# A change to a kernel

A Trainium2 kernel in Tile for eight cores. Each change is traced through the code before it is run; then its result is given, and at the end why.

## The inputs

From the reference program:

~~~python
kernel_name = 'mk_adj_resnorm_d2_adj_64_8d294f'
def setup_float32(seed: int = 0):
    np.random.seed(seed)
    _w = jnp.asarray
    def _rec_inputs():
        import jax
        import jax.numpy as jnp
        _gk = jax.random.key(0)
        x = -0.006082 + 1.001 * jax.random.normal(jax.random.fold_in(_gk, 1), (128, 128, 64), jnp.float32)
        _a = jax.random.bernoulli(jax.random.fold_in(_gk, 2), 0.03125, (128, 128, 128))
        _a = jnp.logical_or(_a, jnp.swapaxes(_a, -1, -2))
        _a = jnp.logical_or(_a, jnp.eye(128, dtype=bool))
        _af = _a.astype(jnp.float32)
        _af = _af * jax.random.uniform(jax.random.fold_in(_gk, 3), (128, 128, 128), jnp.float32, 0.05, 4.42607)
        adj = _af
        return x, adj
    x, adj = _rec_inputs()
    def _L0_gnn_setup():
        import jax, jax.numpy as jnp
        import numpy as np
        key = jax.random.key(0)
        ks = jax.random.split(key, 6)
        B, N, F, H, O = (2, 512, 64, 192, 64)
        x = jax.random.normal(ks[0], (B, N, F), dtype=jnp.float32)
        adj = jax.random.normal(ks[1], (B, N, N), dtype=jnp.float32)
        W1 = jax.random.normal(ks[2], (2 * F, H), dtype=jnp.float32) * (1.0 / np.sqrt(2 * F))
        b1 = jax.random.normal(ks[3], (H,), dtype=jnp.float32) * 0.02
        W2 = jax.random.normal(ks[4], (H, O), dtype=jnp.float32) * (1.0 / np.sqrt(H))
        b2 = jax.random.normal(ks[5], (O,), dtype=jnp.float32) * 0.02
        return {'x': x, 'adj': adj, 'W1': W1, 'b1': b1, 'W2': W2, 'b2': b2}
    _L0_gnn_all = _L0_gnn_setup()
    _L0_gnn_in = {k: v for k, v in _L0_gnn_all.items() if k in ('W1', 'b1', 'W2', 'b2', )}
    del _L0_gnn_all
    def _L1_gnn_setup():
        import jax, jax.numpy as jnp
        import numpy as np
        key = jax.random.key(0)
        ks = jax.random.split(key, 8)
        B, N, D, H, O = (4, 4096, 64, 128, 64)
        feat = jax.random.normal(ks[0], (B, N, D), dtype=jnp.float32)
        adj = jax.random.uniform(ks[1], (B, N, N), dtype=jnp.float32)
        def lin(k, fan_in, fan_out):
            k1, k2 = jax.random.split(k)
            bound = 1.0 / np.sqrt(fan_in)
            W = jax.random.uniform(k1, (fan_in, fan_out), minval=-bound, maxval=bound, dtype=jnp.float32)
            b = jax.random.uniform(k2, (fan_out,), minval=-bound, maxval=bound, dtype=jnp.float32)
            return (W, b)
        W1, b1 = lin(ks[2], D, H)
        W2, b2 = lin(ks[3], H, H)
        W3, b3 = lin(ks[4], H, O)
        return {'feat': feat, 'adj': adj, 'W1': W1, 'b1': b1, 'W2': W2, 'b2': b2, 'W3': W3, 'b3': b3}
    _L1_gnn_all = _L1_gnn_setup()
    _L1_gnn_in = {k: v for k, v in _L1_gnn_all.items() if k in ('W1', 'b1', 'W2', 'b2', 'W3', 'b3', )}
    del _L1_gnn_all
    return {
        "x": x,
        "adj": adj,
        "L0_gnn_W1": _L0_gnn_in["W1"],
        "L0_gnn_b1": _L0_gnn_in["b1"],
        "L0_gnn_W2": _L0_gnn_in["W2"],
        "L0_gnn_b2": _L0_gnn_in["b2"],
        "L1_gnn_W1": _L1_gnn_in["W1"],
        "L1_gnn_b1": _L1_gnn_in["b1"],
        "L1_gnn_W2": _L1_gnn_in["W2"],
        "L1_gnn_b2": _L1_gnn_in["b2"],
        "L1_gnn_W3": _L1_gnn_in["W3"],
        "L1_gnn_b3": _L1_gnn_in["b3"],
    }
def setup_inputs():
    return {k: jnp.asarray(v).astype(jnp.bfloat16) for k, v in setup_float32(0).items()}
~~~

## The kernel

This version passes the check below.

~~~python
import numpy as np
import ml_dtypes
from contextlib import ExitStack
from concourse import mybir
import concourse.bass as bass
from concourse.libnrt import PhysicalAddress, get_dma_mask_from_physical
from concourse.libnrt_rust import logical_to_physical_core_id
BF = mybir.dt.bfloat16
F32 = mybir.dt.float32
OP = mybir.AluOpType
ACTF = mybir.ActivationFunctionType
ENG = mybir.EngineType
NB = 16
N = 128
F = 64
H = 192
EPS = 1e-5
BIG = 8192.0
BLOCKS = [
    [(1, 128, 0, 0, 0, 0), (2, 128, 0, 0, 0, 0), (3, 128, 0, 0, 0, 0), (4, 128, 0, 0, 0, 0)],
    [(5, 128, 24, 4, 25, 2), (6, 128, 23, 4, 26, 2), (7, 126, 22, 4, 0, 0), (10, 82, 19, 6, 0, 0)],
    [(8, 114, 21, 4, 0, 0), (9, 100, 20, 6, 0, 0), (11, 64, 18, 8, 0, 0), (12, 48, 17, 10, 0, 0),
     (13, 36, 16, 14, 0, 0), (14, 26, 15, 18, 0, 0)],
]
VL = 18
VR = 2
EXT = VL + N + VR
BANKW = [sum(m + l + r for (_, m, _, l, _, r) in blk) for blk in BLOCKS]
BANKO = [0, BANKW[0], BANKW[0] + BANKW[1]]
E = sum(BANKW)
NMAX = 4
def _blocks():
    res = []
    for bi, blk in enumerate(BLOCKS):
        off = 0
        for (d, m, dl, l, dr, r) in blk:
            res.append((bi, off, d, m, dl, l, dr, r))
            off += m + l + r
    return res
ALL = _blocks()
def _cnt():
    c = np.zeros(N, np.float32)
    for (_, _, d, m, dl, l, dr, r) in ALL:
        c[:m] += 1
        c[:l] += 1
        c[:r] += 1
    return c
def input_shard_spec():
    C = ("core_a", "core_b", "hbm")
    return {"x": (C, None, None), "adj": (C, None, None)}
def kernel(tc, ins, outs):
    nc = tc.nc
    x, adj, out = ins["x"], ins["adj"], outs[0]
    V, S, G = nc.vector, nc.scalar, nc.gpsimd
    class Tensor:
        clock = 0.0
        def matmul(self, out, lhsT, rhs, **kw):
            n = 1
            for d in rhs.shape[1:]:
                n *= d
            self.clock += max(n, 48) / 1.95 * out.shape[0] / N
            nc.tensor.matmul(out, lhsT=lhsT, rhs=rhs, **kw)
    PE = Tensor()
    ii = np.arange(N)
    ident = np.eye(N)
    up = np.triu(np.ones((N, N)), 1) - BIG * np.eye(N)
    tcmp = np.where(ii[:, None] < ii[None, :], 0.5, -0.5)
    ones = np.ones((N, N))
    iext = np.concatenate([np.arange(VL)[::-1], np.arange(N), np.arange(VR)])
    iext = np.repeat(iext[None, :], N, 0)
    sel = np.zeros((N, N))
    selb = np.zeros((N, N))
    for p in range(N):
        sel[p % 64, p] = 1
        sel[64 + p % 64, p] = 1
        selb[64 + p % 64, p] = -1
    cen = np.kron(np.eye(2), np.eye(F) - np.ones((F, F)) / F)
    cb = np.concatenate([ones, -ones, tcmp, up, iext, ident, cen, sel, selb], 1).astype(ml_dtypes.bfloat16)
    NCB = cb.shape[1]
    cb_d = nc.inline_tensor(cb, name="cb")
    cf_d = nc.inline_tensor(np.stack([ii, np.full(N, BIG + 1), _cnt(), np.full(N, -0.5)], 1).astype(np.float32), name="cf")
    with ExitStack() as st:
        cp = st.enter_context(tc.sbuf_pool(name="const", bufs=1))
        big = st.enter_context(tc.sbuf_pool(name="big", bufs=1))
        wk = st.enter_context(tc.sbuf_pool(name="wk", bufs=2))
        rp = st.enter_context(tc.sbuf_pool(name="rp", bufs=6))
        zp = st.enter_context(tc.psum_pool(name="zp", bufs=4))
        pp = st.enter_context(tc.psum_pool(name="pp", bufs=3))
        yp = st.enter_context(tc.psum_pool(name="yp", bufs=1))
        adjT = big.tile([N, NB, N], BF, name="adjT")
        xz = big.tile([N, NB // 2, 2, 2, F], BF, name="xz")
        cbt = cp.tile([N, NCB], BF, name="cbt")
        cft = cp.tile([N, 4], F32, name="cft")
        w1t = cp.tile([N, H], BF, name="w1t")
        def load_adjT(g):
            nc.sync.dma_start_transpose(
                out=adjT[:, 4 * g:4 * g + 4, :].rearrange("p b j -> p (b j)"),
                in_=adj[4 * g:4 * g + 4].rearrange("b j k -> (b j) k"))
        WA = cp.tile([N, 3, N], BF, name="WA")
        WB = cp.tile([N, 2 * H + 2 * F], BF, name="WB")
        W2A = cp.tile([N, F], BF, name="W2A")
        W2B = cp.tile([N, N], BF, name="W2B")
        b1c = cp.tile([N, 2], BF, name="b1c")
        b2b = cp.tile([N, F], BF, name="b2b")
        G1z = cp.tile([N, 2, N], BF, name="G1z")
        G2 = cp.tile([N, N], BF, name="G2")
        G3 = cp.tile([N, F], BF, name="G3")
        gb = cp.tile([N, 2], BF, name="gb")
        g3b = cp.tile([N, F], BF, name="g3b")
        w2 = ins["L0_gnn_W2"]
        b1 = ins["L0_gnn_b1"]
        C0 = 4 * N + EXT
        G.memset(WA[:], 0.0)
        G.memset(WB[:], 0.0)
        G.memset(W2B[:], 0.0)
        G.memset(G1z[:], 0.0)
        V.memset(xz[:, :, 0, 1, :], 0.0)
        V.memset(xz[:, :, 1, 0, :], 0.0)
        xv = x.rearrange("(p h) j f -> h j p f", h=2)
        xtv = x.rearrange("(p h) j f -> h p j f", h=2)
        load_adjT(0)
        nc.scalar.dma_start(out=cbt[:, 0:C0], in_=cb_d[:, 0:C0])
        nc.sync.dma_start(out=w1t[:], in_=ins["L0_gnn_W1"][:, :])
        nc.scalar.dma_start(out=cbt[:, C0:], in_=cb_d[:, C0:])
        nc.scalar.dma_start(out=cft[:], in_=cf_d[:, :])
        for h in range(2):
            nc.sync.dma_start(out=xz[:, :, h, h, :], in_=xv[h])
        nc.scalar.dma_start(out=W2A[:], in_=w2[0:128, :])
        nc.scalar.dma_start(out=b1c[:, 0:1], in_=b1[0:128].rearrange("(p o) -> p o", o=1))
        for h in range(2):
            hs = slice(64 * h, 64 * h + 64)
            nc.scalar.dma_start(out=b1c[hs, 1:2], in_=b1[128:192].rearrange("(p o) -> p o", o=1))
        load_adjT(1)
        load_adjT(2)
        load_adjT(3)
        for h in range(2):
            hs = slice(64 * h, 64 * h + 64)
            G.dma_start(out=W2B[hs, hs], in_=w2[128:192, :])
        G.dma_start(out=b2b[:], in_=ins["L0_gnn_b2"].rearrange("(o f) -> o f", o=1).broadcast_to([N, F]))
        for h in range(2):
            G.dma_start(out=G1z[64 * h:64 * h + 64, h, :], in_=ins["L1_gnn_W1"][:, :])
        G.dma_start(out=G2[:], in_=ins["L1_gnn_W2"][:, :])
        G.dma_start(out=G3[:], in_=ins["L1_gnn_W3"][:, :])
        G.dma_start(out=gb[:, 0:1], in_=ins["L1_gnn_b1"].rearrange("(p o) -> p o", o=1))
        G.dma_start(out=gb[:, 1:2], in_=ins["L1_gnn_b2"].rearrange("(p o) -> p o", o=1))
        G.dma_start(out=g3b[:], in_=ins["L1_gnn_b3"].rearrange("(o f) -> o f", o=1).broadcast_to([N, F]))
        def cslice(i):
            return cbt[:, i * N:(i + 1) * N]
        ONE, NEG, TC, U_ = [cslice(i) for i in range(4)]
        IE = cbt[:, 4 * N:C0]
        I_, CEN, SEL, SELB = [cbt[:, C0 + i * N:C0 + (i + 1) * N] for i in range(4)]
        pbig = cft[:, 1:2]
        cntc = cft[:, 2:3]
        halfc = cft[:, 3:4]
        b1f = cp.tile([N, 2], F32, name="b1f")
        gbf = cp.tile([N, 2], F32, name="gbf")
        cst = cp.tile([N, 5, 6], F32, name="cst")
        cmv = cp.tile([N, 5, 2], F32, name="cmv")
        ncen = [0]
        def center(src, rows, name):
            i = ncen[0]
            ncen[0] += 1
            dst = cp.tile([N, F], BF, name=name)
            V.bn_stats(cst[rows, i, :], src)
            V.bn_aggr(cmv[rows, i, :], cst[rows, i, :])
            V.tensor_scalar(dst[rows, :], src, cmv[rows, i, 0:1], None, OP.subtract)
            return dst
        mT = big.tile([N, NB, N], BF, name="mT")
        Pm = big.tile([N, NB, EXT], BF, name="Pm")
        PmT = big.tile([N, NB, N], BF, name="PmT")
        R = big.tile([N, NB, EXT], BF, name="R")
        Sg = big.tile([N, NB, E], BF, name="Sg")
        xsT = big.tile([N, NB // 2, EXT], BF, name="xsT")
        xT = big.tile([N, NB // 2, N], BF, name="xT")
        Pk = big.tile([N, NB // 2, 2 * H + 2 * F], BF, name="Pk")
        AT = big.tile([N, NB // 2, 3, N], BF, name="AT")
        M4 = big.tile([N, NB, N], BF, name="M4")
        Bw = big.tile([N, NB, F], BF, name="Bw")
        x1 = big.tile([N, NB, F], BF, name="x1")
        fin = big.tile([N, 4, 256], BF, name="fin")
        def ps():
            return pp.tile([N, 512], F32, name="pst", tag="pp")
        def flat(ap):
            return ap.rearrange("p a b -> p (a b)")
        WT = cp.tile([N, 2, N], BF, name="WT")
        def weights():
            w = ps()
            PE.matmul(w[:, 0:H], lhsT=SEL, rhs=w1t[:], start=True, stop=True, skip_group_check=True)
            PE.matmul(w[:, H:2 * H], lhsT=SELB, rhs=w1t[:], start=False, stop=True, skip_group_check=True)
            wt = ps()
            PE.matmul(wt[:, 0:N], lhsT=w1t[:, 0:128], rhs=SELB, start=True, stop=True, skip_group_check=True)
            PE.matmul(wt[0:64, N:2 * N], lhsT=w1t[:, 128:192], rhs=SELB, start=False, stop=True, skip_group_check=True)
            S.copy(WT[:, 0, :], wt[:, 0:N])
            S.copy(WT[0:64, 1, :], wt[0:64, N:2 * N])
            for h in range(2):
                hs = slice(64 * h, 64 * h + 64)
                S.copy(WB[hs, h * H:h * H + H], w[hs, H:2 * H])
                V.tensor_copy(WA[hs, h, :], w[hs, 0:128])
                V.tensor_copy(WA[hs, 2, hs], w[hs, 128:192])
            yield
            v = ps()
            PE.matmul(v[:, 0:F], lhsT=WT[:, 0, :], rhs=W2A[:], start=True, stop=False, skip_group_check=True)
            PE.matmul(v[:, 0:F], lhsT=WT[0:64, 1, :], rhs=W2B[0:64, 0:64], start=False, stop=True, skip_group_check=True)
            for h in range(2):
                hs = slice(64 * h, 64 * h + 64)
                S.copy(WB[hs, 2 * H + h * F:2 * H + h * F + F], v[hs, 0:F])
            yield
        cens = {}
        def center_weights():
            cens["W2A"] = center(W2A[:], slice(0, N), "W2Ac")
            cens["W2B"] = W2Bc = cp.tile([N, N], BF, name="W2Bc")
            G.memset(W2Bc[:], 0.0)
            for h in range(2):
                hs = slice(64 * h, 64 * h + 64)
                V.bn_stats(cst[hs, 4, :], W2B[hs, hs])
                V.bn_aggr(cmv[hs, 4, :], cst[hs, 4, :])
                V.tensor_scalar(W2Bc[hs, hs], W2B[hs, hs], cmv[hs, 4, 0:1], None, OP.subtract)
            yield
            cens["b2b"] = center(b2b[:], slice(0, N), "b2c")
            cens["G3"] = center(G3[:], slice(0, N), "G3c")
            cens["g3b"] = center(g3b[:], slice(0, N), "g3c")
            V.tensor_copy(gbf[:], gb[:])
            yield
        def sgen(bs, small, banks):
            for (bi, off, d, m, dl, l, dr, r) in ALL:
                if bi not in banks:
                    continue
                o = BANKO[bi] + off
                V.tensor_scalar(Sg[:, bs, o + l:o + l + m], R[:, bs, VL:VL + m], float(d), None, OP.is_equal)
                if l:
                    small.tensor_scalar(Sg[:, bs, o:o + l], R[:, bs, VL - l:VL], float(dl), None, OP.is_equal)
                if r:
                    small.tensor_scalar(Sg[:, bs, o + l + m:o + l + m + r], R[:, bs, VL + N:VL + N + r], float(dr), None, OP.is_equal)
        def prep(b0, nb, small):
            npair = nb // 2
            p0 = b0 // 2
            bs = slice(b0, b0 + nb)
            D = ps()
            PE.matmul(D[:, 0:nb * N], lhsT=ONE, rhs=flat(mT[:, bs, :]), start=True, stop=False)
            for b in range(nb):
                PE.matmul(D[:, b * N:(b + 1) * N], lhsT=mT[:, b0 + b, :], rhs=NEG, start=False, stop=(b == nb - 1))
            comp = wk.tile([N, 4, N], BF, name="comp")
            V.tensor_tensor(comp[:, 0:nb, :], D[:, 0:nb * N].rearrange("p (b j) -> p b j", b=nb), TC[:, None, :].broadcast_to([N, nb, N]), OP.is_lt)
            rn = ps()
            for b in range(nb):
                PE.matmul(rn[:, b * N:(b + 1) * N], lhsT=mT[:, b0 + b, :], rhs=U_, start=True, stop=True, skip_group_check=True)
            Rn = wk.tile([N, 4, N], BF, name="Rn")
            S.activation(flat(Rn[:])[:, 0:nb * N], rn[:, 0:nb * N], ACTF.Identity, bias=pbig)
            yield 1600
            pc = ps()
            for b in range(nb):
                PE.matmul(pc[:, b:b + 1], lhsT=comp[:, b, :], rhs=ONE[:, 0:1], start=True, stop=True, skip_group_check=True)
                PE.matmul(pc[:, nb + b:nb + b + 1], lhsT=mT[:, b0 + b, :], rhs=ONE[:, 0:1], start=True, stop=True, skip_group_check=True)
            posc = wk.tile([N, 8], F32, name="posc")
            V.tensor_copy(posc[:, 0:2 * nb], pc[:, 0:2 * nb])
            degc = wk.tile([N, 4], BF, name="degc")
            for b in range(nb):
                V.tensor_scalar(Pm[:, b0 + b, :], IE, posc[:, b:b + 1], None, OP.is_equal)
            G.tensor_copy(degc[:, 0:nb], posc[:, nb:2 * nb])
            yield 1500
            for q in range(npair):
                rk = ps()
                for b in range(2):
                    PE.matmul(rk[:, b * EXT:(b + 1) * EXT], lhsT=Rn[:, 2 * q + b, :], rhs=Pm[:, b0 + 2 * q + b, :],
                              start=True, stop=True, skip_group_check=True)
                S.copy(flat(R[:, b0 + 2 * q:b0 + 2 * q + 2, :]), rk[:, 0:2 * EXT])
                yield 500
            sgen(bs, small, (0,))
            yield 700
            sgen(bs, small, (1,))
            yield 700
            sgen(bs, small, (2,))
            V.tensor_scalar(M4[:, bs, :], R[:, bs, VL:VL + N], float(NMAX), None, OP.is_le)
            yield 700
            t1 = ps()
            for q in range(npair):
                for h in range(2):
                    PE.matmul(t1[:, q * N:(q + 1) * N], lhsT=xz[:, p0 + q, h, :, :].rearrange("p c f -> p (c f)"), rhs=I_,
                              start=(h == 0), stop=(h == 1), skip_group_check=True)
            S.copy(flat(xT[:, p0:p0 + npair, :]), t1[:, 0:npair * N])
            t2 = ps()
            for q in range(npair):
                for h in range(2):
                    PE.matmul(t2[:, q * EXT:(q + 1) * EXT], lhsT=xz[:, p0 + q, h, :, :].rearrange("p c f -> p (c f)"),
                              rhs=Pm[:, b0 + 2 * q + h, :], start=(h == 0), stop=(h == 1), skip_group_check=True)
            S.copy(flat(xsT[:, p0:p0 + npair, :]), t2[:, 0:npair * EXT])
            yield 1000
            for q in range(npair):
                t3 = ps()
                PE.matmul(t3[:], lhsT=xT[:, p0 + q, :], rhs=WB[:], start=True, stop=True)
                S.copy(Pk[:, p0 + q, :], t3[:])
                t4 = ps()
                for u in range(3):
                    PE.matmul(t4[:, u * N:(u + 1) * N], lhsT=WA[:, u, :], rhs=xsT[:, p0 + q, VL:VL + N], start=True, stop=True, skip_group_check=True)
                S.activation(flat(AT[:, p0 + q, 0:2, :]), t4[:, 0:2 * N], ACTF.Identity, bias=b1f[:, 0:1])
                S.activation(AT[:, p0 + q, 2, :], t4[:, 2 * N:3 * N], ACTF.Identity, bias=b1f[:, 1:2])
                yield 600
            atr = wk.tile([N, 2, 3, N], BF, name="atr")
            V.tensor_scalar(atr[:, 0:npair].rearrange("p a b c -> p (a b c)"), AT[:, p0:p0 + npair].rearrange("p a b c -> p (a b c)"), 0.0, None, OP.max)
            pt = ps()
            for b in range(nb):
                PE.matmul(pt[:, b * N:(b + 1) * N], lhsT=Pm[:, b0 + b, VL:VL + N], rhs=I_, start=True, stop=True, skip_group_check=True)
            S.copy(flat(PmT[:, bs, :]), pt[:, 0:nb * N])
            yield 1600
            t5 = ps()
            for b in range(nb):
                PE.matmul(t5[:, 4 * F + b:4 * F + b + 1], lhsT=Pm[:, b0 + b, VL:VL + N], rhs=degc[:, b:b + 1], start=True, stop=True, skip_group_check=True)
            for q in range(npair):
                PE.matmul(t5[:, q * N:(q + 1) * N], lhsT=atr[:, q, 2, :], rhs=cens["W2B"][:], start=True, stop=False, skip_group_check=True)
                for h in range(2):
                    PE.matmul(t5[:, q * N + h * F:q * N + h * F + F], lhsT=atr[:, q, h, :], rhs=cens["W2A"][:], start=False, stop=True, skip_group_check=True)
            ws = wk.tile([N, 4], F32, name="ws")
            V.tensor_scalar(ws[:, 0:nb], t5[:, 4 * F:4 * F + nb], cntc, 0.0, OP.subtract, OP.min)
            V.tensor_tensor(Bw[:, bs, :], t5[:, 0:nb * F].rearrange("p (b f) -> p b f", b=nb),
                            ws[:, 0:nb, None].broadcast_to([N, nb, F]), OP.mult)
            yield 500
        rstore = {}
        def evac(u, bi, r, z, p):
            w = BANKW[bi]
            cs = slice(BANKO[bi], BANKO[bi] + w)
            if bi == 0:
                V.scalar_tensor_tensor(r[:, cs].rearrange("p (l s) -> p l s", l=NMAX), z[:, 0:w].rearrange("p (l s) -> p l s", l=NMAX), -1.0,
                                       AT[:, p, u, None, :].broadcast_to([N, NMAX, N]), OP.mult, OP.max)
            else:
                S.activation(r[:, cs], z[:, 0:w], ACTF.Relu, bias=b1f[:, (u // 2):(u // 2) + 1])
        def aadd(z, u, bi, p):
            if bi:
                for (bb, off, d, m, dl, l, dr, rr) in ALL:
                    if bb == bi:
                        PE.matmul(z[:, off:off + l + m + rr], lhsT=WA[:, u, :], rhs=xsT[:, p, VL - l:VL + m + rr], start=False, stop=True, skip_group_check=True)
        def main_a(p, u):
            if u not in rstore.setdefault(p, {}):
                rstore[p][u] = rp.tile([N, E], BF, name="r")
            for bi in range(3):
                w = BANKW[bi]
                z = zp.tile([N, 512], F32, name="z")
                PE.matmul(z[:, 0:w], lhsT=Pk[:, p, u * H:u * H + 128], rhs=Sg[:, 2 * p + u, BANKO[bi]:BANKO[bi] + w], start=True, stop=(bi == 0), skip_group_check=True)
                aadd(z, u, bi, p)
                evac(u, bi, rstore[p][u], z, p)
                yield
        def main_b(p, between=lambda: None):
            r = rstore.setdefault(p, {})[2] = rp.tile([N, E], BF, name="r")
            zs = []
            for bi in range(3):
                w = BANKW[bi]
                z = zp.tile([N, 512], F32, name="z")
                for h in range(2):
                    PE.matmul(z[64 * h:64 * h + 64, 0:w], lhsT=Pk[:, p, h * H + 128:h * H + H], rhs=Sg[:, 2 * p + h, BANKO[bi]:BANKO[bi] + w], start=True, stop=(bi == 0), skip_group_check=True)
                zs.append(z)
            between()
            evac(2, 0, r, zs[0], p)
            yield
            for bi in range(1, 3):
                aadd(zs[bi], 2, bi, p)
                evac(2, bi, r, zs[bi], p)
                yield
        ystore = {}
        def w2b(p):
            Y = yp.tile([N, 512], F32, name="Y")
            ystore[p] = Y
            rs = rstore[p]
            for i, (bi, off, d, m, dl, l, dr, rr) in enumerate(ALL):
                o = BANKO[bi] + off
                PE.matmul(Y[:, VL - l:VL + m + rr], lhsT=W2B[:], rhs=rs[2][:, o:o + l + m + rr], start=(i == 0), stop=False, skip_group_check=True)
                if i == 6:
                    yield
            yield
        def w2a(p):
            a = 2 * p
            Y = ystore[p]
            rs = rstore[p]
            for h in range(2):
                PE.matmul(Y[64 * h:64 * h + 64, VL:VL + N], lhsT=Pk[:, p, 2 * H + h * F:2 * H + h * F + F], rhs=M4[:, a + h, :], start=False, stop=False, skip_group_check=True)
            for (bi, off, d, m, dl, l, dr, rr) in ALL:
                o = BANKO[bi] + off
                for h in range(2):
                    PE.matmul(Y[64 * h:64 * h + 64, VL - l:VL + m + rr], lhsT=W2A[:], rhs=rs[h][:, o:o + l + m + rr], start=False, stop=True, skip_group_check=True)
        def epi(p):
            a = 2 * p
            Y = ystore[p]
            yv = wk.tile([N, VL + VR], F32, name="yv")
            yb = wk.tile([N, N], BF, name="yb")
            S.copy(yv[:, 0:VL], Y[:, 0:VL])
            S.copy(yv[:, VL:], Y[:, VL + N:EXT])
            S.copy(yb[:, VL:], Y[:, 2 * VL:VL + N])
            V.tensor_tensor(yv[:, VL - VR:VL], yv[:, VL - VR:VL], yv[:, VL:][:, ::-1], OP.add)
            V.tensor_tensor(yb[:, 0:VL], Y[:, VL:2 * VL], yv[:, 0:VL][:, ::-1], OP.add)
            yield 1700
            tp = ps()
            PE.matmul(tp[:, 0:N], lhsT=yb[:], rhs=CEN, start=True, stop=True)
            ysb = wk.tile([N, N], BF, name="ysb")
            V.tensor_tensor(ysb[:], tp[:, 0:N], flat(Bw[:, a:a + 2, :]), OP.add)
            yield 1200
            l0 = ps()
            PE.matmul(l0[:, 0:N], lhsT=xT[:, p, :], rhs=CEN, start=True, stop=False, skip_group_check=True)
            for h in range(2):
                PE.matmul(l0[:, h * F:(h + 1) * F], lhsT=mT[:, a + h, :], rhs=cens["b2b"][:], start=False, stop=False, skip_group_check=True)
            for h in range(2):
                PE.matmul(l0[:, h * F:(h + 1) * F], lhsT=PmT[:, a + h, :], rhs=ysb[:, h * F:(h + 1) * F], start=False, stop=(h == 1), skip_group_check=True)
            yield from layernorm(l0, 2, x1[:, a:a + 2, :])
        def layernorm(ps_, nb, dst, rows=slice(0, N)):
            rn = rows.stop - rows.start
            src = wk.tile([N, nb * F], F32, name="lnsrc%d" % nb)
            S.copy(src[rows, :], ps_[rows, 0:nb * F])
            stt = wk.tile([N, nb, 6], F32, name="bnst%d" % nb)
            mv = wk.tile([N, nb, 2], F32, name="bnmv%d" % nb)
            for b in range(nb):
                V.bn_stats(stt[rows, b, :], src[rows, b * F:(b + 1) * F])
            for b in range(nb):
                V.bn_aggr(mv[rows, b, :], stt[rows, b, :])
            rs_ = wk.tile([N, nb], F32, name="rstd%d" % nb)
            V.tensor_scalar(rs_[rows, :], mv[rows, :, 1], EPS, None, OP.add)
            G.tensor_tensor(rs_[rows, :], rs_[rows, :], halfc[rows, :].broadcast_to([rn, nb]), OP.pow)
            yield 2600
            V.tensor_tensor(dst[rows], src[rows, 0:nb * F].rearrange("p (b f) -> p b f", b=nb), rs_[rows, :, None].broadcast_to([rn, nb, F]), OP.mult)
            yield 600
        def elu(src, bias, dst, w):
            e = wk.tile([N, 512], BF, name="elue")
            S.activation(e[:, 0:w], src[:, 0:w], ACTF.Exp, bias=bias)
            V.tensor_scalar(e[:, 0:w], e[:, 0:w], 1.0, -1.0, OP.min, OP.add)
            V.scalar_tensor_tensor(dst[:, 0:w], src[:, 0:w], bias, e[:, 0:w], OP.add, OP.max)
        def layer1(b0, nb):
            npair = nb // 2
            g, r0 = b0 // 4, 32 * (b0 % 4)
            rows = slice(r0, r0 + 32 * nb)
            ag = ps()
            for q in range(npair):
                for h in range(2):
                    b = b0 + 2 * q + h
                    PE.matmul(ag[64 * h:64 * h + 64, q * N:(q + 1) * N], lhsT=x1[:, b, :], rhs=adjT[:, b, :], start=True, stop=True, skip_group_check=True)
            agb = wk.tile([N, 2 * N], BF, name="agb")
            S.copy(agb[:, 0:npair * N], ag[:, 0:npair * N])
            x1b = wk.tile([N, 4, F], BF, name="x1b")
            G.tensor_tensor(x1b[:, 0:nb, :], x1[:, b0:b0 + nb, :], cens["g3b"][:, None, :].broadcast_to([N, nb, F]), OP.add)
            yield 1000
            w = npair * N
            h1p = ps()
            for h in range(2):
                PE.matmul(h1p[:, h * w:(h + 1) * w], lhsT=G1z[:, h, :], rhs=agb[:, 0:w], start=True, stop=True, skip_group_check=True)
            h1 = wk.tile([N, 512], BF, name="h1")
            elu(h1p, gbf[:, 0:1], h1, 2 * w)
            yield 2600
            h2p = ps()
            PE.matmul(h2p[:, 0:2 * w], lhsT=G2[:], rhs=h1[:, 0:2 * w], start=True, stop=True)
            h2 = wk.tile([N, 512], BF, name="h2")
            elu(h2p, gbf[:, 1:2], h2, 2 * w)
            yield 2600
            o3 = ps()
            iv = I_.rearrange("p (j c) -> p j c", c=4)
            for c in range(4):
                for t in range(2):
                    for b in range(nb):
                        q, h = b // 2, b % 2
                        oc = o3[r0 + 32 * b:r0 + 32 * b + 32, c * F:(c + 1) * F]
                        if t == 0:
                            PE.matmul(oc, lhsT=iv[:, :, c], rhs=x1b[:, b, :], start=(c == 0), stop=False, skip_group_check=True)
                        else:
                            hv = h2[:, h * w + q * N:h * w + q * N + N].rearrange("p (j c) -> p j c", c=4)
                            PE.matmul(oc, lhsT=hv[:, :, c], rhs=cens["G3"][:], start=False, stop=True, skip_group_check=True)
            yield from layernorm(o3, 4, fin[:, g, :].rearrange("p (c f) -> p c f", c=4), rows)
            pieces.append((g, rows))
        class Side:
            def __init__(self):
                self.q = []
            def add(self, gen):
                self.q.append([gen, 0.0])
            def step(self, c):
                try:
                    lat = next(c[0])
                    c[1] = PE.clock + lat
                except StopIteration:
                    self.q.remove(c)
            def slot(self):
                for c in list(self.q):
                    if c[1] <= PE.clock and c in self.q:
                        self.step(c)
            def finish(self, gen):
                for c in list(self.q):
                    if c[0] is gen:
                        self.q.remove(c)
                for _ in gen:
                    pass
            def earliest(self):
                self.step(min(self.q, key=lambda c: c[1]))
        every = big.tile([N, 8, 4, 256], BF, name="every")
        side = Side()
        preps = {}
        def add_prep(key, b0, nb):
            preps[key] = prep(b0, nb, G)
            side.add(preps[key])
        epis = {}
        def epi_layer1(p):
            yield from epis[p]
            if p < 6:
                side.finish(epis[p - 1])
                yield from layer1(2 * p - 2, 4)
            else:
                yield from layer1(2 * p, 2)
        ov = out[:, :, :].rearrange("b j o -> (b j o)").rearrange("(r g p f) -> p r g f", g=4, p=N, f=256)
        pieces = []
        NPIECE = 5
        waits = []
        def send(cc, final):
            new = [(i, pieces[i]) for i in range(len(waits), len(pieces))]
            for _, (g, rows) in new:
                nc.sync.dma_start(out=ov[rows, 0, g, :], in_=fin[rows, g, :])
            old = [w for w in waits if w is not None]
            for arm in tc.SwitchCoreId([ENG.Pool, ENG.SP]):
                me = arm.logical % 8
                phys = [logical_to_physical_core_id(arm.logical - me + r, arm.node_id_4) for r in range(8)]
                dst = PhysicalAddress.from_phys(phys[0], node_id=arm.node_id_4)
                masks = [get_dma_mask_from_physical(p_, phys[0]) for p_ in phys]
                if me == 0:
                    for i, (g, rows) in old + (new if final else []):
                        cc.wait_entry_barrier(synchronizes=[every[:, :, g, :]])
                        cc.wait_inc(cc.sems[i], sum(bin(m).count("1") for m in masks[1:]), acquire=[every[rows, 1:8, g, :]])
                        nc.sync.dma_start(out=ov[rows, 1:8, g, :], in_=every[rows, 1:8, g, :])
                else:
                    for i, (g, rows) in new:
                        cc.remote_dma(every[rows, me, g, :], fin[rows, g, :], remote_sem=cc.sems[i],
                                      pid=dst.pnc, routing_id=dst.rid, dma_engine_mask=masks[me])
            waits[:] = [None] * len(waits) + new
        def manual():
            return tc.manual_schedule(engines={ENG.PE, ENG.Activation, ENG.DVE, ENG.Pool})
        def mask(b0, nb):
            V.tensor_scalar(mT[:, b0:b0 + nb, :], adjT[:, b0:b0 + nb, :], 0.0, None, OP.is_gt)
        PREPS = {1: (2, 2), 2: (4, 2), 3: (6, 4), 5: (10, 4), 7: (14, 2)}
        PSTART = {0: [1], 1: [2, 3], 3: [5], 5: [7]}
        def pair(p):
            if p in preps:
                side.finish(preps[p])
            for q in PSTART.get(p, []):
                b0, nb = PREPS[q]
                mask(b0, nb)
                add_prep(q, b0, nb)
            if p < 2:
                next(cw)
            def run(gen):
                for _ in gen:
                    side.slot()
            if p == 0:
                run(main_a(p, 0))
                run(main_a(p, 1))
                run(main_b(p))
                run(w2b(p))
            else:
                run(main_b(p, lambda: finish_w2(p - 1)))
                run(main_a(p, 0))
                run(w2b(p))
                run(main_a(p, 1))
        def finish_w2(p):
            w2a(p)
            epis[p] = epi(p)
            side.add(epi_layer1(p) if p % 2 or p >= 6 else epis[p])
        with manual():
            wg = weights()
            mask(0, 2)
            first = prep(0, 2, V)
            next(first)
            next(wg)
            next(first)
            V.tensor_copy(b1f[:], b1c[:])
            next(first)
            next(wg)
            for _ in range(5):
                next(first)
            cw = center_weights()
            side.add(first)
            for p in range(4):
                pair(p)
        with tc.collective(replica_groups=[list(range(8))], shared_outs=[every[:]], sems=NPIECE) as cc:
            for p in range(4, 8):
                with manual():
                    pair(p)
                if len(pieces) > len(waits):
                    send(cc, False)
            with manual():
                finish_w2(7)
                while side.q and len(pieces) < NPIECE - 1:
                    side.earliest()
            if len(pieces) > len(waits):
                send(cc, False)
            with manual():
                while side.q:
                    side.earliest()
            send(cc, True)
~~~

## The check

Each version is built for the chip and then run in the instruction-level simulator with its race detector on. The run must end, and the outputs must be finite and agree with the reference within bounds. A version can fail by a data race, a semaphore race, a deadlock, NaN or inf, wrong values, a read of memory that it has not written, or a refusal by the build. The simulator fills memory that was never written with NaN and refuses most reads of bytes that still belong to an earlier tile. Tile gives a tile its slot at its first write; tiles of one tag take their slots in the order in which the code first writes them, while other ready work may be reordered; a deadlock over slots is found when the kernel is built. The race detector takes semaphore waits and drains, with what follows from them, as order. Queue order serves between TensorE's matmuls and transposes, except in the row-tile case below; on another engine it does not order a compute instruction's write after an earlier compute instruction's read, whatever the distance. It also counts as data races, when nothing orders them, two engines on one PSUM bank and 32-partition quadrant, reads included; two matmuls from different row tiles of one tiling mode into one bank and quadrant; and two Pool instructions in which different Q7 cores both read or both write the same 16 partitions, the cores being counted from each operand's start partition. A wait on an engine's compute instruction covers its earlier compute instructions. Most reads of SBUF or PSUM bytes last written under another tensor's name are refused, padding included.

## Change 1, to the kernel above

~~~diff
--- before.py
+++ after.py
@@ -82,7 +82,7 @@
     with ExitStack() as st:
         cp = st.enter_context(tc.sbuf_pool(name="const", bufs=1))
         big = st.enter_context(tc.sbuf_pool(name="big", bufs=1))
-        wk = st.enter_context(tc.sbuf_pool(name="wk", bufs=2))
+        wk = st.enter_context(tc.sbuf_pool(name="wk", bufs=4))
         rp = st.enter_context(tc.sbuf_pool(name="rp", bufs=6))
         zp = st.enter_context(tc.psum_pool(name="zp", bufs=4))
         pp = st.enter_context(tc.psum_pool(name="pp", bufs=3))
@@ -264,7 +264,7 @@
                     PE.matmul(rk[:, b * EXT:(b + 1) * EXT], lhsT=Rn[:, 2 * q + b, :], rhs=Pm[:, b0 + 2 * q + b, :],
                               start=True, stop=True, skip_group_check=True)
                 S.copy(flat(R[:, b0 + 2 * q:b0 + 2 * q + 2, :]), rk[:, 0:2 * EXT])
-                yield 500
+                yield 700
             sgen(bs, small, (0,))
             yield 700
             sgen(bs, small, (1,))
@@ -382,10 +382,11 @@
             yb = wk.tile([N, N], BF, name="yb")
             S.copy(yv[:, 0:VL], Y[:, 0:VL])
             S.copy(yv[:, VL:], Y[:, VL + N:EXT])
-            S.copy(yb[:, VL:], Y[:, 2 * VL:VL + N])
+            S.copy(yb[:], Y[:, VL:VL + N])
+            yield 600
             V.tensor_tensor(yv[:, VL - VR:VL], yv[:, VL - VR:VL], yv[:, VL:][:, ::-1], OP.add)
-            V.tensor_tensor(yb[:, 0:VL], Y[:, VL:2 * VL], yv[:, 0:VL][:, ::-1], OP.add)
-            yield 1700
+            V.tensor_tensor(yb[:, 0:VL], yb[:, 0:VL], yv[:, 0:VL][:, ::-1], OP.add)
+            yield 900
             tp = ps()
             PE.matmul(tp[:, 0:N], lhsT=yb[:], rhs=CEN, start=True, stop=True)
             ysb = wk.tile([N, N], BF, name="ysb")
@@ -402,6 +403,7 @@
             rn = rows.stop - rows.start
             src = wk.tile([N, nb * F], F32, name="lnsrc%d" % nb)
             S.copy(src[rows, :], ps_[rows, 0:nb * F])
+            yield 600
             stt = wk.tile([N, nb, 6], F32, name="bnst%d" % nb)
             mv = wk.tile([N, nb, 2], F32, name="bnmv%d" % nb)
             for b in range(nb):
@@ -411,14 +413,16 @@
             rs_ = wk.tile([N, nb], F32, name="rstd%d" % nb)
             V.tensor_scalar(rs_[rows, :], mv[rows, :, 1], EPS, None, OP.add)
             G.tensor_tensor(rs_[rows, :], rs_[rows, :], halfc[rows, :].broadcast_to([rn, nb]), OP.pow)
-            yield 2600
+            yield 2000
             V.tensor_tensor(dst[rows], src[rows, 0:nb * F].rearrange("p (b f) -> p b f", b=nb), rs_[rows, :, None].broadcast_to([rn, nb, F]), OP.mult)
             yield 600
         def elu(src, bias, dst, w):
             e = wk.tile([N, 512], BF, name="elue")
             S.activation(e[:, 0:w], src[:, 0:w], ACTF.Exp, bias=bias)
+            yield 1300
             V.tensor_scalar(e[:, 0:w], e[:, 0:w], 1.0, -1.0, OP.min, OP.add)
             V.scalar_tensor_tensor(dst[:, 0:w], src[:, 0:w], bias, e[:, 0:w], OP.add, OP.max)
+            yield 1400
         def layer1(b0, nb):
             npair = nb // 2
             g, r0 = b0 // 4, 32 * (b0 % 4)
@@ -438,13 +442,11 @@
             for h in range(2):
                 PE.matmul(h1p[:, h * w:(h + 1) * w], lhsT=G1z[:, h, :], rhs=agb[:, 0:w], start=True, stop=True, skip_group_check=True)
             h1 = wk.tile([N, 512], BF, name="h1")
-            elu(h1p, gbf[:, 0:1], h1, 2 * w)
-            yield 2600
+            yield from elu(h1p, gbf[:, 0:1], h1, 2 * w)
             h2p = ps()
             PE.matmul(h2p[:, 0:2 * w], lhsT=G2[:], rhs=h1[:, 0:2 * w], start=True, stop=True)
             h2 = wk.tile([N, 512], BF, name="h2")
-            elu(h2p, gbf[:, 1:2], h2, 2 * w)
-            yield 2600
+            yield from elu(h2p, gbf[:, 1:2], h2, 2 * w)
             o3 = ps()
             iv = I_.rearrange("p (j c) -> p j c", c=4)
             for c in range(4):
~~~

### Trace

1. The hunks, in order.
 - `wk` pool: `bufs` 2 to 4, every wk tag.
 - `prep`: the rank loop yields 700 instead of 500, which alters side timing only.
 - `epi`: ScalarE copies all of `Y[:, VL:VL + N]` into `yb`; a new yield; VectorE adds the fold in place in `yb` instead of reading `Y`.
 - `layernorm`: a yield after `S.copy(src...)`, and 2600 becomes 2000.
 - `elu`: becomes a generator with a yield between the Exp and the two VectorE ops, and one at its end.
 - `layer1`: `yield from elu(...)` replaces call plus yield, twice.

2. SBUF for `bufs=4`, in bytes per partition. One set of wk: comp, Rn, elue, h1, h2 and lnsrc4 at 1024 each give 6144; atr 1536; lnsrc2, agb and x1b 512 each; yb and ysb 256 each; small tiles about 480. That is about 10.2 KB, so about 41 KB for four. `big`: `Sg` is 16*1446*2 = 46272, `every` 16384, `Pk` 8192, and the whole pool 117504. `rp`: 6*2892, about 17.4 KB. `const` about 7.7 KB. The total is about 184 KB against roughly 208 KiB usable (the Trainium skill, SBUF). PSUM stays 4+3+1 = 8 banks. Space is not the failure.

3. `epi` coverage. EXT = 18+128+2 = 148. `yv[:, 0:18]` comes from Y 0:18 and `yv[:, 18:20]` from Y 146:148; `yb` 0:128 comes from Y 18:146. Before, `yb[:, 18:]` came from Y 36:146, the same mapping, and `yb[:, 0:18]` from Y 18:36. The new add has output and in0 on identical bytes, `yb[:, 0:18]`, so the in-place order per element is safe, and in1 is fp32 in SBUF on the same start partition. Everything read has been written under its own name.
   Numerically, 18 columns now round to bf16 once before the add and again after. The result was already bf16, so the extra error is about half an ulp in those columns, and layernorm follows.

4. `Y` has one slot (`yp` bufs=1). Does every reader of Y(p) stand before the first write of Y(p+1) by `w2b`? All three reads are in the first step of `epi`. `finish_w2(p)` runs from `between()` in `main_b(p+1)` and adds the generator with ready time 0.0. The next `yield` of `main_b` enters `side.slot()`, which steps it since `0.0 <= PE.clock`. `w2b(p+1)` comes later in `pair`. The VectorE read of Y is now gone, so Y is freed by ScalarE alone, in the right order.

5. `elu` and the `pp` slots. `h1p` is a `ps()` tile; Exp reads it, then comes `yield 1300`, and only afterwards does `V.scalar_tensor_tensor(dst..., src[:, 0:w], ...)` read it again. Before, every `ps()` tile was finished before a yield; now one of three slots stays held while other generators take `ps()` tiles in fixed engine order. Can the slots run out? Tile takes slots from a free pool, so others can circulate through the remaining ones. A tile whose readers are already issued frees its slot unaided; a deadlock needs three tiles in the held state and a further `ps()` write ahead of their VectorE reads.

6. Count of held tiles. One layer1 holds at most one (h1p or h2p, never both, since h2p follows the VectorE reads of h1p). Layer1 runs for p = 1, 3, 5, 6, 7.
   First trips: a pair costs about 5.3 us of `PE.clock` (three z groups of about 1.2 us, w2b 0.74, w2a 0.8). Epi latencies sum to 5.9 us and layer1 to 9.6. Generator 1 starts in pair 2 and holds at roughly 7 to 11 us; generator 3 starts two pairs later, at about 10.6 us, and holds 7 us after that. So one is held, leaving two slots for preps and epis.
   Last trips: generators 5, 6 and 7 can coexist. Three held at once would use all three slots, but then no other generator exists: preps and lower epis are done, and the next step of any of the three is the VectorE half of its `elu`, which allocates no `ps()` and frees a slot. With two held, the third generator still has one slot. No cycle appears.

7. Is a strict rotation of slots a danger? It would make the third later `ps()` write wait for h1p's later VectorE read, while VectorE work ahead of that read may need that matmul. The description of the scheduler is allocation from the free pool at the first write, so rotation is not what the printed facts support; it remains the main residual doubt.

8. wk tags with holds: `elue`, `x1b`, `h1`, `h2`, `agb` are held by at most three generators, against four slots. `yv`, `yb` and `lnsrc2` are held by no more than two epis at once. `posc`, `degc` and the other prep tiles overlap for two preps. None of these reaches four.

9. Bank conflicts: ScalarE Exp and the VectorE read of h1p sit on one bank. The first VectorE op reads `e`, written by Exp, and the second reads the result of the first, so Exp has completed. `layernorm` copies its PSUM tile before the new yield, so nothing of `o3` or `l0` is held over it.

10. Pool ordering. The `pow` of layer1(7) acts on rows 64:128, so Q7 cores 0-3 read `halfc` partitions that cores 4-7 read in full-row `pow` ops. Could the `pow` of layer1(5) now stand unordered beside it? In the tail, `PE.clock` is nearly frozen; generator 5 is near h2p when generator 7 begins epi. Stepping by ready time, generator 5 reaches its `pow` before generator 7 issues its `x1b` add. The o3 matmuls of 7 wait on that Pool add, which covers earlier Pool work, and the last `pow` follows them through ScalarE and VectorE. Layer1(6) uses rows 0:64, disjoint partitions. Ordered.

11. Pieces and sends. `pieces.append` still follows the last layernorm step. The tail loop stops at four pieces, so the last send always has one new piece, and indices are identical on all cores. Different send points alter only grouping; each `cc.sems[i]` keeps one wait and seven senders. `side.finish(epis[p - 1])` still precedes the layer1 reads of `x1`.

12. Weighing: no certain fault emerges. The riskiest new access is the VectorE read of `src` in `elu` after `yield 1300`. It is closed by at most one held `pp` tile per layer1, at most three layer1 generators, and a release step that needs no new tile. If that reasoning failed, the first failure would be a slot deadlock at build. The forecast is a pass.

Verdict before the run: it passes the check (chance of passing: 77 in 100).

### Result

The version passed the check.

## Why change 1 passed

A near version deadlocked:

~~~text
concourse.bass_interp.DeadlockException: Deadlock detected!
Tile lnsrc4_3328 (needed by I-3329, InstTensorCopy from kernel.py::405) is waiting for a slot of tag 'lnsrc4' (without tag= or offset=, a tile's tag is its name) of pool 'wk' (bufs=2); all of that tag's slots are held by lnsrc4_3234, lnsrc4_3273.
If the tiles on a line above must be live at the same time, raise bufs= for their tag or give some of them another tag.
Core 0, ins I-3332, InstBNStats from kernel.py::410 deadlocked waiting for instruction I-3329, InstTensorCopy from kernel.py::405 to complete in instruction I-3332
[cut]
~~~

From that version to this one:

~~~diff
--- before.py
+++ after.py
@@ -83,5 +83,5 @@
         cp = st.enter_context(tc.sbuf_pool(name="const", bufs=1))
         big = st.enter_context(tc.sbuf_pool(name="big", bufs=1))
-        wk = st.enter_context(tc.sbuf_pool(name="wk", bufs=2))
+        wk = st.enter_context(tc.sbuf_pool(name="wk", bufs=4))
         rp = st.enter_context(tc.sbuf_pool(name="rp", bufs=6))
         zp = st.enter_context(tc.psum_pool(name="zp", bufs=4))
@@ -383,8 +383,8 @@
             S.copy(yv[:, 0:VL], Y[:, 0:VL])
             S.copy(yv[:, VL:], Y[:, VL + N:EXT])
-            S.copy(yb[:, VL:], Y[:, 2 * VL:VL + N])
+            S.copy(yb[:], Y[:, VL:VL + N])
             yield 600
             V.tensor_tensor(yv[:, VL - VR:VL], yv[:, VL - VR:VL], yv[:, VL:][:, ::-1], OP.add)
-            V.tensor_tensor(yb[:, 0:VL], Y[:, VL:2 * VL], yv[:, 0:VL][:, ::-1], OP.add)
+            V.tensor_tensor(yb[:, 0:VL], yb[:, 0:VL], yv[:, 0:VL][:, ::-1], OP.add)
             yield 900
             tp = ps()
~~~

The place where this could most easily break is the tag `lnsrc4`. In `layernorm` the tile is written by `S.copy(src[rows, :], ps_[rows, 0:nb * F])`, and its last reader, `V.tensor_tensor(dst[rows], src[rows, ...` , now comes two yields later, after the new `yield 600` and after `yield 2000`. Between them other side generators can write their own `lnsrc4`.

The near version has the same split with `bufs=2`. Its message says that `lnsrc4_3328`, needed by the copy I-3329, waits for a slot while `lnsrc4_3234` and `lnsrc4_3273` hold both, and that BNStats I-3332 waits for that copy. Likely the three are the layer1 generators of the late pairs. The third's VectorE `bn_stats` then stands in program order before the VectorE multiply that would release an earlier tile, so under `manual()` nothing can free a slot.

Here `wk = st.enter_context(tc.sbuf_pool(name="wk", bufs=4))` gives that tag four slots. Three live tiles fit, and the copy needs no release. The rule comes from the message: a tag's tiles that are live together must not exceed `bufs`. The other differing lines, the copy `S.copy(yb[:], Y[:, VL:VL + N])` and the in-place fold, do not touch `lnsrc4`.

On a chip. No chip run of this version is shown, and a pass in the simulator leaves that open.

The trace in hindsight. The forecast was right. Step 8 decided it: at most three generators, four slots. But it lists "`elue`, `x1b`, `h1`, `h2`, `agb`" and omits `lnsrc4`, the tag that overflowed with two; the count carries over unchanged.

Step 2's "6*2892, about 17.4 KB" holds: E = 512+486+448 = 1446, two bytes each, gives 2892 bytes, times six 17352. Its "about 184 KB" leaves ample room.

Step 12 names "the VectorE read of `src` in `elu`" as riskiest; the near version, which has the same `elu`, broke on `lnsrc4` in `wk` instead.

The result settles step 7's doubt about `pp` for this schedule. Steps 6 and 10 rest on estimated `PE.clock` times, a guess; the pass shows no deadlock or race in the order actually built.

To carry over. When yields are added between a pool tile's write and its last read in interleaved generators under manual order, count for every tag of the pool how many generators can hold it at once, and compare with `bufs`, not only for the PSUM tags.
